# A change to a kernel

A Trainium2 kernel in Tile. Each change is traced through the code before it is run; then its result is given, and at the end why.

## The inputs

The reference program's inputs, by name, type and shape:

~~~text
x: float32 [16, 64, 64, 128]
L0_conv_wf0: float32 [128, 128]
L0_conv_uf0: float32 [128, 128]
L0_conv_bf0: float32 [128]
L0_conv_wf1: float32 [128, 128]
L0_conv_uf1: float32 [128, 128]
L0_conv_bf1: float32 [128]
L0_conv_wi: float32 [128, 128]
L0_conv_ui: float32 [128, 128]
L0_conv_bi: float32 [128]
L0_conv_wo: float32 [128, 128]
L0_conv_uo: float32 [128, 128]
L0_conv_bo: float32 [128]
L0_conv_wc: float32 [128, 128]
L0_conv_uc: float32 [128, 128]
L0_conv_bc: float32 [128]
L1_conv_in_w: float32 [512, 128]
L1_conv_conv_w: float32 [256, 4]
L1_conv_conv_b: float32 [256]
L1_conv_x_w: float32 [40, 256]
L1_conv_dt_w: float32 [256, 8]
L1_conv_dt_b: float32 [256]
L1_conv_A_log: float32 [256, 16]
L1_conv_D: float32 [256]
L1_conv_out_w: float32 [128, 256]
~~~

## The kernel

This version passes the check below.

~~~python
from contextlib import ExitStack
import concourse.bass as bass
import concourse.tile as tile
from concourse import mybir
from concourse._compat import with_exitstack
from concourse.masks import make_identity
F32 = mybir.dt.float32
AF = mybir.ActivationFunctionType
ALU = mybir.AluOpType
PSUM = bass.MemoryType.PSUM
DRAM = bass.MemoryType.DRAM
P = 128
B, HH, WW, C = 16, 64, 64, 128
L = HH * WW
GROUP = 4
GN_EPS = 1e-5
DI, NS, RANK, TAPS = 256, 16, 8, 4
NH = DI // P
NDBL = RANK + 2 * NS
T = 512
NCH = L // T
PAD = TAPS - 1
NB = T // P
HB = B // 2
GI = P // HB
def bc(ap, axis, n):
    ap = ap.unsqueeze(axis)
    shape = list(ap.shape)
    shape[axis] = n
    return ap.to_broadcast(shape)
@with_exitstack
def conv_preact_kernel(ctx: ExitStack, tc: tile.TileContext, a: dict):
    nc = tc.nc
    x, out = a["x"], a["out"]
    const = ctx.enter_context(tc.tile_pool(name="const", bufs=1))
    dram = ctx.enter_context(tc.tile_pool(name="dram", bufs=1, space=DRAM))
    x1 = dram.tile([B * L, C], F32, name="x1")
    ident = const.tile([P, P], F32, name="ident")
    make_identity(nc, ident)
    eps = const.tile([P, 1], F32, name="eps")
    nc.vector.memset(eps, GN_EPS)
    gavg = const.tile([P, P // GROUP, GROUP], F32, name="gavg")
    gsum = const.tile([P, P // GROUP], F32, name="gsum")
    nc.vector.tensor_reduce(
        gsum, ident.rearrange("p (g k) -> p g k", k=GROUP), mybir.AxisListType.X, ALU.add
    )
    nc.vector.tensor_scalar_mul(gavg, bc(gsum, 2, GROUP), 1.0 / GROUP)
    gavg = gavg.rearrange("p g k -> p (g k)")
    def group_norm(pool, psum, mv, n, tag):
        pm = psum.tile([P, n], F32, name=f"pm_{tag}", tag="misc")
        nc.tensor.matmul(pm, lhsT=gavg, rhs=mv[:, :, 0], start=True, stop=True)
        mean = pool.tile([P, n], F32, name=f"mean_{tag}", tag="gn_mean")
        nc.vector.tensor_copy(mean, pm)
        dev = pool.tile([P, n], F32, name=f"dev_{tag}", tag="gn_dev")
        nc.vector.tensor_sub(dev, mv[:, :, 0], mean)
        sq = pool.tile([P, n], F32, name=f"sq_{tag}", tag="gn_sq")
        nc.vector.tensor_mul(sq, dev, dev)
        nc.vector.tensor_add(sq, sq, mv[:, :, 1])
        pv = psum.tile([P, n], F32, name=f"pv_{tag}", tag="misc")
        nc.tensor.matmul(pv, lhsT=gavg, rhs=sq, start=True, stop=True)
        std = pool.tile([P, n], F32, name=f"std_{tag}", tag="gn_std")
        nc.scalar.activation(std, pv, AF.Sqrt, bias=eps)
        scale = pool.tile([P, n], F32, name=f"scale_{tag}", tag="gn_scale")
        nc.vector.reciprocal(scale, std)
        shift = pool.tile([P, n], F32, name=f"shift_{tag}", tag="gn_shift")
        nc.vector.scalar_tensor_tensor(shift, mean, -1.0, scale, ALU.mult, ALU.mult)
        return scale, shift
    layer0(tc, a, const, ident, group_norm, x, x1)
    layer1(tc, a, const, ident, group_norm, x1, out)
def layer0(tc, a, const, ident, group_norm, x, x1):
    nc = tc.nc
    gates = ["f0", "f1", "i", "o", "c"]
    with ExitStack() as ctx:
        wp = ctx.enter_context(tc.tile_pool(name="l0w", bufs=1))
        xp = ctx.enter_context(tc.tile_pool(name="l0x", bufs=8))
        gp = ctx.enter_context(tc.tile_pool(name="l0g", bufs=2))
        psum = ctx.enter_context(tc.tile_pool(name="l0p", bufs=3, space=PSUM))
        SB = 8
        mv = wp.tile([P, B, 2], F32, name="mv")
        for b in range(B):
            stats = gp.tile([P, NCH, 6], F32, name=f"stats_{b}", tag="stats")
            xb = x[b].rearrange("h w c -> (h w) c").rearrange("(p n) c -> p n c", p=P)
            for q in range(L // P // SB):
                xs = xp.tile([P, SB, C], F32, name=f"xs_{b}_{q}", tag="xs", bufs=4)
                nc.sync.dma_start(xs, xb[:, q * SB : (q + 1) * SB, :])
                for g in range(SB // NB):
                    pt = psum.tile([P, T], F32, name=f"ps_{b}_{q}_{g}", tag="misc")
                    for j in range(NB):
                        nc.tensor.transpose(pt[:, j * P : (j + 1) * P], xs[:, g * NB + j, :], ident)
                    nc.vector.bn_stats(stats[:, q * (SB // NB) + g, :], pt)
            nc.vector.bn_aggr(mv[:, b, :], stats.rearrange("p n s -> p (n s)"))
        w_sb = wp.tile([P, 5, C], F32, name="w_sb")
        u_sb = wp.tile([P, 5, C], F32, name="u_sb")
        b_sb = wp.tile([P, 5], F32, name="b_sb")
        for n, g in enumerate(gates):
            nc.scalar.dma_start(w_sb[:, n, :], a[f"L0_conv_w{g}"])
            nc.scalar.dma_start(u_sb[:, n, :], a[f"L0_conv_u{g}"])
            nc.scalar.dma_start(b_sb[:, n : n + 1], a[f"L0_conv_b{g}"].unsqueeze(1))
        scale, shift = group_norm(wp, psum, mv, B, "l0")
        state = {}
        for w in range(2):
            for s in "hc":
                for par in range(2):
                    t = wp.tile([P, HH + 1, HB], F32, name=f"{s}_{w}_{par}")
                    nc.vector.memset(t, 0.0)
                    state[s, w, par] = t
        def rows_of(t, w, k, i, m):
            return bass.AP(
                t.tensor,
                t.offset + w * HB * L * C + i * (WW - 1) * C + k * C,
                [[(WW - 1) * C, m], [L * C, HB], [1, C]],
            )
        def blocks_of(n):
            return [(g, min(GI, n - g * GI)) for g in range(-(-n // GI))]
        def load(k, w):
            lo, hi = max(0, k - (WW - 1)), min(HH - 1, k)
            n = hi - lo + 1
            nm = f"{k}_{w}"
            xl = xp.tile([P, T // P, C], F32, name=f"xl_{nm}", tag="xl")
            for g, m in blocks_of(n):
                nc.sync.dma_start(xl[: m * HB, g, :], rows_of(x, w, k, lo + g * GI, m))
            pt = psum.tile([P, T], F32, name=f"pt_{nm}", tag="misc")
            for g, m in blocks_of(n):
                r = m * HB
                nc.tensor.transpose(pt[:, g * P : g * P + r], xl[:r, g, :], ident[:r, :r])
            xn = gp.tile([P, HH, HB], F32, name=f"xn_{nm}", tag="xn", bufs=3)
            xv = xn[:, :n, :]
            nc.vector.tensor_mul(
                xv,
                pt[:, : n * HB].rearrange("p (i b) -> p i b", b=HB),
                bc(scale[:, w * HB : (w + 1) * HB], 1, n),
            )
            nc.vector.tensor_add(xv, xv, bc(shift[:, w * HB : (w + 1) * HB], 1, n))
            return k, w, lo, n, nm, xl, xv
        def cell(loaded):
            k, w, lo, n, nm, _, xv = loaded
            cols = n * HB
            hp, cp = state["h", w, (k + 1) % 2], state["c", w, (k + 1) % 2]
            hn, cn = state["h", w, k % 2], state["c", w, k % 2]
            up, left = slice(lo, lo + n), slice(lo + 1, lo + 1 + n)
            hs = gp.tile([P, HH, HB], F32, name=f"hs_{nm}", tag="hs")
            nc.vector.tensor_add(hs[:, :n, :], hp[:, up, :], hp[:, left, :])
            rec = [hp[:, up, :], hp[:, left, :]] + [hs[:, :n, :]] * 3
            act = []
            for gi, g in enumerate(gates):
                pg = psum.tile([P, T], F32, name=f"pg_{g}_{nm}", tag="gate", bufs=5)
                pgv = pg[:, :cols]
                nc.tensor.matmul(pgv, lhsT=w_sb[:, gi, :], rhs=xv, start=True, stop=False)
                nc.tensor.matmul(pgv, lhsT=u_sb[:, gi, :], rhs=rec[gi], start=False, stop=True)
                ag = gp.tile([P, HH, HB], F32, name=f"a_{g}_{nm}", tag=f"a_{g}")
                agv = ag[:, :n, :]
                nc.scalar.activation(
                    agv.rearrange("p i b -> p (i b)"),
                    pgv,
                    AF.Tanh if g == "c" else AF.Sigmoid,
                    bias=b_sb[:, gi : gi + 1],
                )
                act.append(agv)
            f0, f1, it, ot, cand = act
            nc.gpsimd.tensor_mul(f0, f0, cp[:, up, :])
            nc.vector.tensor_mul(f1, f1, cp[:, left, :])
            nc.vector.tensor_mul(it, it, cand)
            nc.vector.tensor_add(f0, f0, f1)
            nc.vector.tensor_add(cn[:, left, :], f0, it)
            nc.scalar.activation(cand, cn[:, left, :], AF.Tanh)
            nc.vector.tensor_mul(hn[:, left, :], ot, cand)
        def store(loaded):
            k, w, lo, n, nm, xl, _ = loaded
            hv = state["h", w, k % 2][:, lo + 1 : lo + 1 + n, :].rearrange("p i b -> p (i b)")
            ph = psum.tile([P, T // P, C], F32, name=f"ph_{nm}", tag="misc")
            for g, m in blocks_of(n):
                r = m * HB
                nc.tensor.transpose(ph[:r, g, :], hv[:, g * P : g * P + r], ident)
            full = n // GI
            if full:
                nc.vector.tensor_add(xl[:, :full, :], ph[:, :full, :], xl[:, :full, :])
            if n % GI:
                r = (n % GI) * HB
                nc.vector.tensor_add(xl[:r, full, :], ph[:r, full, :], xl[:r, full, :])
            for g, m in blocks_of(n):
                nc.scalar.dma_start(rows_of(x1, w, k, lo + g * GI, m), xl[: m * HB, g, :])
        steps = [(k, w) for k in range(HH + WW - 1) for w in range(2)]
        before, now = None, load(*steps[0])
        for n in range(len(steps)):
            after = load(*steps[n + 1]) if n + 1 < len(steps) else None
            cell(now)
            if before:
                store(before)
            before, now = now, after
        store(before)
def layer1(tc, a, const, ident, group_norm, x1, out):
    nc = tc.nc
    with ExitStack() as ctx:
        wp = ctx.enter_context(tc.tile_pool(name="l1w", bufs=1))
        xp = ctx.enter_context(tc.tile_pool(name="l1x", bufs=2))
        gp = ctx.enter_context(tc.tile_pool(name="l1g", bufs=2))
        cp = ctx.enter_context(tc.tile_pool(name="l1c", bufs=2))
        vp = ctx.enter_context(tc.tile_pool(name="l1v", bufs=1))
        sp = ctx.enter_context(tc.tile_pool(name="l1s", bufs=2))
        psum = ctx.enter_context(tc.tile_pool(name="l1p", bufs=2, space=PSUM))
        def halves(name, n):
            t = wp.tile([P, NH, n], F32, name=f"{name}_sb")
            src = a[f"L1_conv_{name}"]
            if len(src.shape) == 1:
                src = src.unsqueeze(1)
            nc.scalar.dma_start(t, src.rearrange("(h p) n -> p h n", p=P))
            return t
        in_wT = wp.tile([P, 2 * DI], F32, name="in_wT")
        nc.scalar.dma_start(in_wT, a["L1_conv_in_wT"])
        dt_wT = wp.tile([RANK, DI], F32, name="dt_wT")
        nc.scalar.dma_start(dt_wT, a["L1_conv_dt_wT"])
        x_wT = halves("x_wT", NDBL)
        out_wT = halves("out_wT", C)
        conv_w, conv_b = halves("conv_w", TAPS), halves("conv_b", 1)
        dt_b, dvec = halves("dt_b", 1), halves("D", 1)
        amat = halves("A_log", NS)
        nc.scalar.activation(amat, amat, AF.Exp)
        nc.vector.tensor_scalar_mul(amat, amat, -1.0)
        sel = wp.tile([NDBL, 2 * NS, P], F32, name="sel")
        nc.vector.tensor_copy(sel, bc(ident[:NDBL, RANK:NDBL], 2, P))
        xT = vp.tile([P, L], F32, name="xT")
        xpre = vp.tile([P, NH, L + 2 * PAD], F32, name="xpre")
        zs = vp.tile([P, NH, L], F32, name="zs")
        yf = vp.tile([P, NH, L], F32, name="yf")
        nc.vector.memset(xpre[:, :, :PAD], 0.0)
        nc.vector.memset(xpre[:, :, PAD + L :], 0.0)
        carry = wp.tile([P, 2, NH, NS], F32, name="carry")
        def tokens(t, b, c):
            r = b * L + c * T
            return t[r : r + T, :].rearrange("(j p) c -> p j c", p=P)
        def order(b):
            both = [[(0, c) for c in range(NCH)], [(1, c) for c in reversed(range(NCH))]]
            return both[b % 2] + both[1 - b % 2]
        norm = {}
        def read(b, c):
            if b not in norm:
                norm[b] = gp.tile([P, NCH, 6], F32, name=f"st_{b}", tag="stats")
            xl = xp.tile([P, NB, C], F32, name=f"xl_{b}_{c}", tag="xl")
            nc.sync.dma_start(xl, tokens(x1, b, c))
            pt = psum.tile([P, T], F32, name=f"pt_{b}_{c}", tag="misc")
            for j in range(NB):
                nc.tensor.transpose(pt[:, j * P : (j + 1) * P], xl[:, j, :], ident)
            nc.scalar.copy(xT[:, c * T : (c + 1) * T], pt)
            nc.vector.bn_stats(norm[b][:, c, :], xT[:, c * T : (c + 1) * T])
        def normal(b):
            mv = gp.tile([P, 1, 2], F32, name=f"mv_{b}", tag="mv")
            nc.vector.bn_aggr(mv[:, 0, :], norm[b].rearrange("p n s -> p (n s)"))
            norm[b] = group_norm(gp, psum, mv, 1, f"l1_{b}")
        def project(b, c):
            scale, shift = norm[b]
            sl = slice(c * T, (c + 1) * T)
            nc.vector.tensor_scalar(xT[:, sl], xT[:, sl], scale, shift, ALU.mult, ALU.add)
            for m in range(2 * NH):
                pp = psum.tile([P, T], F32, name=f"pp_{b}_{c}_{m}", tag="misc")
                nc.tensor.matmul(
                    pp, lhsT=in_wT[:, m * P : (m + 1) * P], rhs=xT[:, sl], start=True, stop=True
                )
                if m < NH:
                    nc.scalar.copy(xpre[:, m, PAD + c * T : PAD + (c + 1) * T], pp)
                else:
                    nc.scalar.activation(zs[:, m - NH, sl], pp, AF.Silu)
        def prepare(b, d, c, tiles):
            nm = f"{b}_{d}_{c}"
            xc = cp.tile([P, NH, T], F32, name=f"xc_{nm}", tag="xc")
            dbl = cp.tile([NDBL, T], F32, name=f"dbl_{nm}", tag="dbl")
            dt = cp.tile([P, NH, T], F32, name=f"dt_{nm}", tag="dt")
            dtx = cp.tile([P, NH, T], F32, name=f"dtx_{nm}", tag="dtx")
            tiles.update(xc=xc, dbl=dbl, dt=dt, dtx=dtx)
            acc = sp.tile([P, NH, T], F32, name=f"acc_{nm}", tag="acc", bufs=1)
            tap = sp.tile([P, NH, T], F32, name=f"tap_{nm}", tag="tap", bufs=1)
            for k in range(TAPS):
                t0 = c * T + (k if d == 0 else 2 * PAD - k)
                for h in range(NH):
                    nc.gpsimd.tensor_scalar(
                        (acc if k == 0 else tap)[:, h, :],
                        xpre[:, h, t0 : t0 + T],
                        conv_w[:, h, k : k + 1],
                        conv_b[:, h, :] if k == 0 else 0.0,
                        ALU.mult,
                        ALU.add,
                    )
                if k:
                    nc.gpsimd.tensor_add(acc, acc, tap)
                yield
            yield
            nc.scalar.activation(xc, acc, AF.Silu)
            yield
            pd = psum.tile([NDBL, T], F32, name=f"pd_{nm}", tag="misc")
            for h in range(NH):
                nc.tensor.matmul(
                    pd, lhsT=x_wT[:, h, :], rhs=xc[:, h, :], start=(h == 0), stop=(h == NH - 1)
                )
            nc.scalar.copy(dbl, pd)
            yield
            e = sp.tile([P, NH, T], F32, name=f"e_{nm}", tag="acc", bufs=1)
            u = sp.tile([P, NH, T], F32, name=f"u_{nm}", tag="tap", bufs=1)
            for h in range(NH):
                pv = psum.tile([P, T], F32, name=f"pv_{nm}_{h}", tag="misc")
                nc.tensor.matmul(
                    pv, lhsT=dt_wT[:, h * P : (h + 1) * P], rhs=dbl[:RANK, :], start=True, stop=True
                )
                nc.scalar.activation(e[:, h, :], pv, AF.Abs, bias=dt_b[:, h, :])
                nc.vector.tensor_scalar(dt[:, h, :], pv, dt_b[:, h, :], 0.0, ALU.add, ALU.max)
            yield
            nc.scalar.activation(e, e, AF.Exp, scale=-1.0)
            nc.gpsimd.tensor_scalar(u, e, 1.0, 1.0, ALU.mult, ALU.add)
            yield
            nc.scalar.activation(dtx, u, AF.Ln)
            nc.gpsimd.tensor_scalar(u, u, 1.0, -1.0, ALU.mult, ALU.add)
            nc.gpsimd.tensor_sub(e, e, u)
            yield
            nc.gpsimd.tensor_add(e, e, dtx)
            nc.gpsimd.tensor_add(dt, dt, e)
            yield
            yield
            yield
            nc.vector.tensor_mul(dtx, dt, xc)
            yield
            for h in range(NH):
                nc.gpsimd.tensor_scalar(
                    xc[:, h, :], xc[:, h, :], dvec[:, h, :], 0.0, ALU.mult, ALU.add
                )
        def scan(b, n, tiles, aside):
            d, c = order(b)[n]
            first, second = n % NCH == 0, n >= NCH
            nm = f"{b}_{d}_{c}"
            rev = slice(None, None, -1 if d else 1)
            last = 0 if d else T - 1
            py = [
                psum.tile([P, T], F32, name=f"py_{nm}_{h}", tag=f"py{h}", bufs=1) for h in range(NH)
            ]
            def rows(s):
                both = []
                for k, t in enumerate(("pb", "pc")):
                    pt = psum.tile([P, T], F32, name=f"{t}_{nm}_{s}", tag=t)
                    nc.tensor.matmul(
                        pt, lhsT=sel[:, k * NS + s, :], rhs=tiles["dbl"], start=True, stop=True
                    )
                    both.append(bc(pt, 1, NH))
                return both
            ahead = rows(0)
            for s in range(NS):
                brow, crow = ahead
                da = sp.tile([P, NH, T], F32, name=f"da_{nm}_{s}", tag="da")
                for h in range(NH):
                    nc.scalar.activation(
                        da[:, h, :], tiles["dt"][:, h, :], AF.Exp, scale=amat[:, h, s : s + 1]
                    )
                dbx = sp.tile([P, NH, T], F32, name=f"dbx_{nm}_{s}", tag="dbx", bufs=3)
                nc.vector.tensor_mul(dbx, tiles["dtx"], brow)
                hst = sp.tile([P, NH, T], F32, name=f"hst_{nm}_{s}", tag="hst")
                for h in range(NH):
                    nc.vector.tensor_tensor_scan(
                        hst[:, h, rev],
                        da[:, h, rev],
                        dbx[:, h, rev],
                        0.0 if first else carry[:, d, h, s : s + 1],
                        ALU.mult,
                        ALU.add,
                    )
                nc.gpsimd.tensor_copy(carry[:, d, :, s : s + 1], hst[:, :, last : last + 1])
                if s + 1 < NS:
                    ahead = rows(s + 1)
                nc.vector.tensor_mul(dbx, hst, crow)
                for h in range(NH):
                    nc.tensor.matmul(
                        py[h], lhsT=ident, rhs=dbx[:, h, :], start=(s == 0), stop=(s == NS - 1)
                    )
                aside(s)
            sl = slice(c * T, (c + 1) * T)
            y = yf[:, :, sl]
            for h in range(NH):
                if second:
                    nc.vector.tensor_add(y[:, h, :], y[:, h, :], py[h])
                else:
                    nc.scalar.copy(y[:, h, :], py[h])
            nc.gpsimd.tensor_add(y, y, tiles["xc"])
            if not second:
                return
            nc.gpsimd.tensor_mul(y, y, zs[:, :, sl])
            xr = xp.tile([P, NB, C], F32, name=f"xr_{nm}", tag="xr")
            nc.sync.dma_start(xr, tokens(x1, b, c))
            po = psum.tile([P, NB, C], F32, name=f"po_{nm}", tag="misc")
            for j in range(NB):
                for h in range(NH):
                    nc.tensor.matmul(
                        po[:, j, :],
                        lhsT=y[:, h, j * P : (j + 1) * P],
                        rhs=out_wT[:, h, :],
                        start=(h == 0),
                        stop=(h == NH - 1),
                    )
            nc.vector.tensor_add(xr, xr, po)
            nc.sync.dma_start(tokens(out, b, c), xr)
        def project_aside(b, n):
            if n == 0 and b > 0:
                project(b, order(b - 1)[-1][1])
            elif n > NCH and b + 1 < B:
                project(b + 1, order(b)[n - 1][1])
        def read_aside(b, n):
            if b + 1 < B:
                if 0 < n <= NCH:
                    read(b + 1, n - 1)
                if n == NCH:
                    normal(b + 1)
        for c in range(NCH):
            read(0, c)
        normal(0)
        for c in range(NCH):
            project(0, c)
        tiles = {}
        for _ in prepare(0, *order(0)[0], tiles):
            pass
        for b in range(B):
            for n in range(2 * NCH):
                following = {}
                parts = iter(())
                if (b, n) != (B - 1, 2 * NCH - 1):
                    nb, nn = (b, n + 1) if n + 1 < 2 * NCH else (b + 1, 0)
                    parts = prepare(nb, *order(nb)[nn], following)
                def aside(s):
                    if s == 1:
                        read_aside(b, n)
                    if s == 5:
                        project_aside(b, n)
                    next(parts, None)
                scan(b, n, tiles, aside)
                for _ in parts:
                    pass
                tiles = following
_TRANSPOSED = ["in_w", "x_w", "dt_w", "out_w"]
_SHAPE = (B, HH, WW, C)
def kernel(**inputs):
    import numpy as _np
    import concourse.bacc as _bacc
    from concourse.bass_utils import run_bass_kernel_spmd as _run
    nc = _bacc.Bacc("TRN2", target_bir_lowering=False, num_devices=1)
    arrays, args = {}, {}
    for name, v in inputs.items():
        v = _np.asarray(v)
        if name.removeprefix("L1_conv_") in _TRANSPOSED:
            name, v = name + "T", v.T
        v = _np.ascontiguousarray(v)
        arrays[f"in_{name}_dram"] = v
        args[name] = nc.dram_tensor(
            f"in_{name}_dram", v.shape, mybir.dt.from_np(v.dtype), kind="ExternalInput"
        ).ap()
    got = nc.dram_tensor("out_0_dram", (B * L, C), F32, kind="ExternalOutput").ap()
    args["out"] = got
    with tile.TileContext(nc) as tc:
        conv_preact_kernel(tc, args)
    r = _run(nc, [arrays], core_ids=[0])
    return r.results[0]["out_0_dram"].reshape(_SHAPE)
~~~

## The check

Each version is built for the chip and then run in the instruction-level simulator with its race detector on. The run must end, and the outputs must be finite and agree with the reference within bounds. A version can fail by a data race, a semaphore race, a deadlock, NaN or inf, wrong values, a read of memory that it has not written, or a refusal by the build. The simulator fills memory that was never written with NaN and refuses most reads of bytes that still belong to an earlier tile. Tile gives a tile its slot at its first write; tiles of one tag take their slots in the order in which the code first writes them, while other ready work may be reordered; a deadlock over slots is found when the kernel is built.

## Change 1, to the kernel above

~~~diff
--- before.py
+++ after.py
@@ -197,7 +197,8 @@
         cp = ctx.enter_context(tc.tile_pool(name="l1c", bufs=2))
         vp = ctx.enter_context(tc.tile_pool(name="l1v", bufs=1))
         sp = ctx.enter_context(tc.tile_pool(name="l1s", bufs=2))
-        psum = ctx.enter_context(tc.tile_pool(name="l1p", bufs=2, space=PSUM))
+        dp = ctx.enter_context(tc.tile_pool(name="l1d", bufs=3, space=DRAM))
+        psum = ctx.enter_context(tc.tile_pool(name="l1p", bufs=1, space=PSUM))
         def halves(name, n):
             t = wp.tile([P, NH, n], F32, name=f"{name}_sb")
             src = a[f"L1_conv_{name}"]
@@ -211,223 +212,376 @@
         nc.scalar.dma_start(dt_wT, a["L1_conv_dt_wT"])
         x_wT = halves("x_wT", NDBL)
         out_wT = halves("out_wT", C)
-        conv_w, conv_b = halves("conv_w", TAPS), halves("conv_b", 1)
+        conv_b = halves("conv_b", 1)
         dt_b, dvec = halves("dt_b", 1), halves("D", 1)
         amat = halves("A_log", NS)
         nc.scalar.activation(amat, amat, AF.Exp)
         nc.vector.tensor_scalar_mul(amat, amat, -1.0)
-        sel = wp.tile([NDBL, 2 * NS, P], F32, name="sel")
-        nc.vector.tensor_copy(sel, bc(ident[:NDBL, RANK:NDBL], 2, P))
-        xT = vp.tile([P, L], F32, name="xT")
-        xpre = vp.tile([P, NH, L + 2 * PAD], F32, name="xpre")
-        zs = vp.tile([P, NH, L], F32, name="zs")
+        wk = wp.tile([P, TAPS, DI], F32, name="wk")
+        cw = sp.tile([P, NH, T], F32, name="cw", tag="hst", bufs=3)
+        cwv = cw.rearrange("p h t -> p (h t)")[:, : DI * TAPS]
+        cw_src = a["L1_conv_conv_w"]
+        nc.scalar.dma_start(cwv, bass.AP(cw_src.tensor, cw_src.offset, [[0, P], [1, DI * TAPS]]))
+        for k in range(TAPS):
+            nc.vector.tensor_mul(
+                wk[:, k, :], in_wT[:, :DI], cwv.rearrange("p (d k) -> p k d", k=TAPS)[:, k, :]
+            )
+        sel = wp.tile([NDBL, NS, P], F32, name="sel")
+        nc.vector.tensor_copy(sel, bc(ident[:NDBL, RANK + NS : NDBL], 2, P))
+        xT = []
+        for i in range(2):
+            t = vp.tile([P, L + 2 * PAD], F32, name=f"xT{i}")
+            nc.vector.memset(t[:, :PAD], 0.0)
+            nc.vector.memset(t[:, PAD + L :], 0.0)
+            xT.append(t)
         yf = vp.tile([P, NH, L], F32, name="yf")
-        nc.vector.memset(xpre[:, :, :PAD], 0.0)
-        nc.vector.memset(xpre[:, :, PAD + L :], 0.0)
         carry = wp.tile([P, 2, NH, NS], F32, name="carry")
         def tokens(t, b, c):
             r = b * L + c * T
             return t[r : r + T, :].rearrange("(j p) c -> p j c", p=P)
-        def order(b):
-            both = [[(0, c) for c in range(NCH)], [(1, c) for c in reversed(range(NCH))]]
-            return both[b % 2] + both[1 - b % 2]
+        order = [(0, c) for c in range(NCH)] + [(1, c) for c in reversed(range(NCH))]
+        NP = len(order)
+        CG = 4
+        POOL_C = (1, 4, 7, 9, 11, 13)
+        def misc(name):
+            return psum.tile([P, T], F32, name=name, tag="misc")
         norm = {}
-        def read(b, c):
+        raw = {}
+        def read_load(b, c):
+            xl = xp.tile([P, NB, C], F32, name=f"xl_{b}_{c}", tag="xl")
+            nc.sync.dma_start(xl, tokens(x1, b, c))
+            raw[b, c] = xl
+        def read_turn(b, c):
             if b not in norm:
                 norm[b] = gp.tile([P, NCH, 6], F32, name=f"st_{b}", tag="stats")
-            xl = xp.tile([P, NB, C], F32, name=f"xl_{b}_{c}", tag="xl")
-            nc.sync.dma_start(xl, tokens(x1, b, c))
-            pt = psum.tile([P, T], F32, name=f"pt_{b}_{c}", tag="misc")
+            xl = raw.pop((b, c))
+            pt = misc(f"pt_{b}_{c}")
             for j in range(NB):
                 nc.tensor.transpose(pt[:, j * P : (j + 1) * P], xl[:, j, :], ident)
-            nc.scalar.copy(xT[:, c * T : (c + 1) * T], pt)
-            nc.vector.bn_stats(norm[b][:, c, :], xT[:, c * T : (c + 1) * T])
+            dst = xT[b % 2][:, PAD + c * T : PAD + (c + 1) * T]
+            nc.scalar.copy(dst, pt)
+            nc.vector.bn_stats(norm[b][:, c, :], dst)
         def normal(b):
             mv = gp.tile([P, 1, 2], F32, name=f"mv_{b}", tag="mv")
             nc.vector.bn_aggr(mv[:, 0, :], norm[b].rearrange("p n s -> p (n s)"))
             norm[b] = group_norm(gp, psum, mv, 1, f"l1_{b}")
-        def project(b, c):
+        def normalise(b, c):
             scale, shift = norm[b]
-            sl = slice(c * T, (c + 1) * T)
-            nc.vector.tensor_scalar(xT[:, sl], xT[:, sl], scale, shift, ALU.mult, ALU.add)
-            for m in range(2 * NH):
-                pp = psum.tile([P, T], F32, name=f"pp_{b}_{c}_{m}", tag="misc")
+            dst = xT[b % 2][:, PAD + c * T : PAD + (c + 1) * T]
+            nc.scalar.activation(dst, dst, AF.Identity, bias=shift, scale=scale)
+        class Pass:
+            def __init__(self, b, n):
+                self.b, self.n = b, n
+                self.d, self.c = order[n]
+                self.second = n >= NCH
+                self.first = n % NCH == 0
+                self.nm = f"{b}_{n}"
+                self.rev = slice(None, None, -1 if self.d else 1)
+                self.last = 0 if self.d else T - 1
+                self.brow, self.crow, self.h, self.hc, self.da, self.dbx = {}, {}, {}, {}, {}, {}
+                self.pc = {}
+                self.summed = 0
+                self.py = None
+            def conv(self, h):
+                if h == 0:
+                    self.xc = cp.tile([P, NH, T], F32, name=f"xc_{self.nm}", tag="xc")
+                pp = misc(f"pp_{self.nm}_{h}")
+                for k in range(TAPS):
+                    t0 = self.c * T + (k if self.d == 0 else 2 * PAD - k)
+                    nc.tensor.matmul(
+                        pp,
+                        lhsT=wk[:, k, h * P : (h + 1) * P],
+                        rhs=xT[self.b % 2][:, t0 : t0 + T],
+                        start=(k == 0),
+                        stop=(k == TAPS - 1),
+                    )
+                nc.scalar.activation(self.xc[:, h, :], pp, AF.Identity, bias=conv_b[:, h, :])
+            def gate(self, h):
+                if not self.second:
+                    return
+                if h == 0:
+                    self.z = cp.tile([P, NH, T], F32, name=f"z_{self.nm}", tag="z", bufs=1)
+                pp = misc(f"pz_{self.nm}_{h}")
+                t0 = PAD + self.c * T
                 nc.tensor.matmul(
-                    pp, lhsT=in_wT[:, m * P : (m + 1) * P], rhs=xT[:, sl], start=True, stop=True
+                    pp,
+                    lhsT=in_wT[:, (NH + h) * P : (NH + h + 1) * P],
+                    rhs=xT[self.b % 2][:, t0 : t0 + T],
+                    start=True,
+                    stop=True,
                 )
-                if m < NH:
-                    nc.scalar.copy(xpre[:, m, PAD + c * T : PAD + (c + 1) * T], pp)
+                nc.scalar.copy(self.z[:, h, :], pp)
+            def silu(self):
+                nc.scalar.activation(self.xc, self.xc, AF.Silu)
+                if self.second:
+                    nc.scalar.activation(self.z, self.z, AF.Silu)
+            def xproj(self):
+                pd = psum.tile([NDBL, T], F32, name=f"pd_{self.nm}", tag="misc")
+                for h in range(NH):
+                    nc.tensor.matmul(
+                        pd,
+                        lhsT=x_wT[:, h, :],
+                        rhs=self.xc[:, h, :],
+                        start=(h == 0),
+                        stop=(h == NH - 1),
+                    )
+                self.dbl = cp.tile([NDBL, T], F32, name=f"dbl_{self.nm}", tag="dbl")
+                nc.scalar.copy(self.dbl, pd)
+                self.dram = dp.tile([2 * NS, T], F32, name=f"rows_{self.nm}", tag="rows")
+                nc.sync.dma_start(self.dram, self.dbl[RANK:NDBL, :])
+            def spread(self, row, n):
+                src = bass.AP(
+                    self.dram.tensor, self.dram.offset + row * T, [[0, P], [T, n], [1, T]]
+                )
+                if row < NS:
+                    t = sp.tile([P, n, T], F32, name=f"br_{self.nm}_{row}", tag="br", bufs=3)
+                    for i in range(n):
+                        self.brow[row + i] = t[:, i, :]
                 else:
-                    nc.scalar.activation(zs[:, m - NH, sl], pp, AF.Silu)
-        def prepare(b, d, c, tiles):
-            nm = f"{b}_{d}_{c}"
-            xc = cp.tile([P, NH, T], F32, name=f"xc_{nm}", tag="xc")
-            dbl = cp.tile([NDBL, T], F32, name=f"dbl_{nm}", tag="dbl")
-            dt = cp.tile([P, NH, T], F32, name=f"dt_{nm}", tag="dt")
-            dtx = cp.tile([P, NH, T], F32, name=f"dtx_{nm}", tag="dtx")
-            tiles.update(xc=xc, dbl=dbl, dt=dt, dtx=dtx)
-            acc = sp.tile([P, NH, T], F32, name=f"acc_{nm}", tag="acc", bufs=1)
-            tap = sp.tile([P, NH, T], F32, name=f"tap_{nm}", tag="tap", bufs=1)
-            for k in range(TAPS):
-                t0 = c * T + (k if d == 0 else 2 * PAD - k)
+                    t = sp.tile([P, n, T], F32, name=f"cr_{self.nm}_{row}", tag="cr", bufs=3)
+                    for i in range(n):
+                        self.crow[row - NS + i] = t[:, i, :]
+                nc.sync.dma_start(t, src)
+            def dtproj(self, h):
+                if h == 0:
+                    self.dt = cp.tile([P, NH, T], F32, name=f"dt_{self.nm}", tag="dt")
+                pv = misc(f"pv_{self.nm}_{h}")
+                nc.tensor.matmul(
+                    pv,
+                    lhsT=dt_wT[:, h * P : (h + 1) * P],
+                    rhs=self.dbl[:RANK, :],
+                    start=True,
+                    stop=True,
+                )
+                nc.scalar.activation(self.dt[:, h, :], pv, AF.Identity, bias=dt_b[:, h, :])
+            def softplus(self):
+                nc.scalar.activation(self.dt, self.dt, AF.Softplus)
+            def times(self, h):
+                if h == 0:
+                    self.dtx = cp.tile([P, NH, T], F32, name=f"dtx_{self.nm}", tag="dtx")
+                pv = misc(f"pt_{self.nm}_{h}")
+                nc.scalar.copy(pv, self.dt[:, h, :])
+                nc.vector.tensor_mul(self.dtx[:, h, :], pv, self.xc[:, h, :])
+            def decay(self, s):
                 for h in range(NH):
-                    nc.gpsimd.tensor_scalar(
-                        (acc if k == 0 else tap)[:, h, :],
-                        xpre[:, h, t0 : t0 + T],
-                        conv_w[:, h, k : k + 1],
-                        conv_b[:, h, :] if k == 0 else 0.0,
+                    t = psum.tile([P, T], F32, name=f"da_{self.nm}_{s}_{h}", tag="da", bufs=3)
+                    nc.scalar.activation(
+                        t, self.dt[:, h, :], AF.Exp, scale=amat[:, h, s : s + 1]
+                    )
+                    self.da[s, h] = t
+            def drive(self, s):
+                t = sp.tile([P, NH, T], F32, name=f"dbx_{self.nm}_{s}", tag="dbx", bufs=3)
+                nc.gpsimd.tensor_mul(t, self.dtx, bc(self.brow.pop(s), 1, NH))
+                self.dbx[s] = t
+            def scan(self, s):
+                t = sp.tile([P, NH, T], F32, name=f"hst_{self.nm}_{s}", tag="hst", bufs=3)
+                dbx = self.dbx.pop(s)
+                for h in range(NH):
+                    nc.vector.tensor_tensor_scan(
+                        t[:, h, self.rev],
+                        self.da.pop((s, h))[:, self.rev],
+                        dbx[:, h, self.rev],
+                        0.0 if self.first else carry[:, self.d, h, s : s + 1],
                         ALU.mult,
                         ALU.add,
                     )
-                if k:
-                    nc.gpsimd.tensor_add(acc, acc, tap)
-                yield
-            yield
-            nc.scalar.activation(xc, acc, AF.Silu)
-            yield
-            pd = psum.tile([NDBL, T], F32, name=f"pd_{nm}", tag="misc")
-            for h in range(NH):
-                nc.tensor.matmul(
-                    pd, lhsT=x_wT[:, h, :], rhs=xc[:, h, :], start=(h == 0), stop=(h == NH - 1)
+                self.h[s] = t
+            def keep(self, s):
+                nc.scalar.copy(
+                    carry[:, self.d, :, s : s + 1], self.h[s][:, :, self.last : self.last + 1]
                 )
-            nc.scalar.copy(dbl, pd)
-            yield
-            e = sp.tile([P, NH, T], F32, name=f"e_{nm}", tag="acc", bufs=1)
-            u = sp.tile([P, NH, T], F32, name=f"u_{nm}", tag="tap", bufs=1)
-            for h in range(NH):
-                pv = psum.tile([P, T], F32, name=f"pv_{nm}_{h}", tag="misc")
-                nc.tensor.matmul(
-                    pv, lhsT=dt_wT[:, h * P : (h + 1) * P], rhs=dbl[:RANK, :], start=True, stop=True
-                )
-                nc.scalar.activation(e[:, h, :], pv, AF.Abs, bias=dt_b[:, h, :])
-                nc.vector.tensor_scalar(dt[:, h, :], pv, dt_b[:, h, :], 0.0, ALU.add, ALU.max)
-            yield
-            nc.scalar.activation(e, e, AF.Exp, scale=-1.0)
-            nc.gpsimd.tensor_scalar(u, e, 1.0, 1.0, ALU.mult, ALU.add)
-            yield
-            nc.scalar.activation(dtx, u, AF.Ln)
-            nc.gpsimd.tensor_scalar(u, u, 1.0, -1.0, ALU.mult, ALU.add)
-            nc.gpsimd.tensor_sub(e, e, u)
-            yield
-            nc.gpsimd.tensor_add(e, e, dtx)
-            nc.gpsimd.tensor_add(dt, dt, e)
-            yield
-            yield
-            yield
-            nc.vector.tensor_mul(dtx, dt, xc)
-            yield
-            for h in range(NH):
-                nc.gpsimd.tensor_scalar(
-                    xc[:, h, :], xc[:, h, :], dvec[:, h, :], 0.0, ALU.mult, ALU.add
-                )
-        def scan(b, n, tiles, aside):
-            d, c = order(b)[n]
-            first, second = n % NCH == 0, n >= NCH
-            nm = f"{b}_{d}_{c}"
-            rev = slice(None, None, -1 if d else 1)
-            last = 0 if d else T - 1
-            py = [
-                psum.tile([P, T], F32, name=f"py_{nm}_{h}", tag=f"py{h}", bufs=1) for h in range(NH)
-            ]
-            def rows(s):
-                both = []
-                for k, t in enumerate(("pb", "pc")):
-                    pt = psum.tile([P, T], F32, name=f"{t}_{nm}_{s}", tag=t)
+            def crow_psum(self, s):
+                if s in POOL_C:
+                    return
+                t = psum.tile([P, T], F32, name=f"pc_{self.nm}_{s}", tag="pc", bufs=2)
+                nc.tensor.matmul(t, lhsT=sel[:, s, :], rhs=self.dbl, start=True, stop=True)
+                self.pc[s] = t
+            def out_of(self, s):
+                t = sp.tile([P, NH, T], F32, name=f"hc_{self.nm}_{s}", tag="hc", bufs=3)
+                if s in POOL_C:
+                    nc.gpsimd.tensor_mul(t, self.h.pop(s), bc(self.crow.pop(s), 1, NH))
+                else:
+                    nc.vector.tensor_mul(t, self.h.pop(s), bc(self.pc.pop(s), 1, NH))
+                self.hc[s] = t
+            def sums(self, s):
+                sl = slice(self.c * T, (self.c + 1) * T)
+                if self.py is None:
+                    self.py = [
+                        psum.tile([P, T], F32, name=f"py_{self.nm}_{h}", tag=f"py{h}")
+                        for h in range(NH)
+                    ]
+                    if self.second:
+                        for h in range(NH):
+                            nc.tensor.matmul(
+                                self.py[h], lhsT=ident, rhs=yf[:, h, sl], start=True, stop=False
+                            )
+                hc = self.hc.pop(s)
+                for h in range(NH):
                     nc.tensor.matmul(
-                        pt, lhsT=sel[:, k * NS + s, :], rhs=tiles["dbl"], start=True, stop=True
-                    )
-                    both.append(bc(pt, 1, NH))
-                return both
-            ahead = rows(0)
-            for s in range(NS):
-                brow, crow = ahead
-                da = sp.tile([P, NH, T], F32, name=f"da_{nm}_{s}", tag="da")
+                        self.py[h],
+                        lhsT=ident,
+                        rhs=hc[:, h, :],
+                        start=(self.summed == 0 and not self.second),
+                        stop=(self.summed == NS - 1),
+                    )
+                self.summed += 1
+            def finish(self):
+                sl = slice(self.c * T, (self.c + 1) * T)
+                if self.second:
+                    self.y = cp.tile([P, NH, T], F32, name=f"y_{self.nm}", tag="y", bufs=1)
                 for h in range(NH):
-                    nc.scalar.activation(
-                        da[:, h, :], tiles["dt"][:, h, :], AF.Exp, scale=amat[:, h, s : s + 1]
-                    )
-                dbx = sp.tile([P, NH, T], F32, name=f"dbx_{nm}_{s}", tag="dbx", bufs=3)
-                nc.vector.tensor_mul(dbx, tiles["dtx"], brow)
-                hst = sp.tile([P, NH, T], F32, name=f"hst_{nm}_{s}", tag="hst")
-                for h in range(NH):
-                    nc.vector.tensor_tensor_scan(
-                        hst[:, h, rev],
-                        da[:, h, rev],
-                        dbx[:, h, rev],
-                        0.0 if first else carry[:, d, h, s : s + 1],
+                    py = self.py[h]
+                    nc.vector.scalar_tensor_tensor(
+                        py if self.second else yf[:, h, sl],
+                        self.xc[:, h, :],
+                        dvec[:, h, :],
+                        py,
                         ALU.mult,
                         ALU.add,
                     )
-                nc.gpsimd.tensor_copy(carry[:, d, :, s : s + 1], hst[:, :, last : last + 1])
-                if s + 1 < NS:
-                    ahead = rows(s + 1)
-                nc.vector.tensor_mul(dbx, hst, crow)
+                    if self.second:
+                        nc.vector.tensor_mul(self.y[:, h, :], py, self.z[:, h, :])
+            def residual(self):
+                self.xr = xp.tile([P, NB, C], F32, name=f"xr_{self.nm}", tag="xr")
+                nc.sync.dma_start(self.xr, tokens(x1, self.b, self.c))
+            def project(self):
+                po = misc(f"po_{self.nm}")
                 for h in range(NH):
                     nc.tensor.matmul(
-                        py[h], lhsT=ident, rhs=dbx[:, h, :], start=(s == 0), stop=(s == NS - 1)
-                    )
-                aside(s)
-            sl = slice(c * T, (c + 1) * T)
-            y = yf[:, :, sl]
-            for h in range(NH):
-                if second:
-                    nc.vector.tensor_add(y[:, h, :], y[:, h, :], py[h])
-                else:
-                    nc.scalar.copy(y[:, h, :], py[h])
-            nc.gpsimd.tensor_add(y, y, tiles["xc"])
-            if not second:
-                return
-            nc.gpsimd.tensor_mul(y, y, zs[:, :, sl])
-            xr = xp.tile([P, NB, C], F32, name=f"xr_{nm}", tag="xr")
-            nc.sync.dma_start(xr, tokens(x1, b, c))
-            po = psum.tile([P, NB, C], F32, name=f"po_{nm}", tag="misc")
-            for j in range(NB):
-                for h in range(NH):
-                    nc.tensor.matmul(
-                        po[:, j, :],
-                        lhsT=y[:, h, j * P : (j + 1) * P],
-                        rhs=out_wT[:, h, :],
+                        po,
+                        lhsT=out_wT[:, h, :],
+                        rhs=self.y[:, h, :],
                         start=(h == 0),
                         stop=(h == NH - 1),
                     )
-            nc.vector.tensor_add(xr, xr, po)
-            nc.sync.dma_start(tokens(out, b, c), xr)
-        def project_aside(b, n):
-            if n == 0 and b > 0:
-                project(b, order(b - 1)[-1][1])
-            elif n > NCH and b + 1 < B:
-                project(b + 1, order(b)[n - 1][1])
-        def read_aside(b, n):
-            if b + 1 < B:
-                if 0 < n <= NCH:
-                    read(b + 1, n - 1)
-                if n == NCH:
-                    normal(b + 1)
-        for c in range(NCH):
-            read(0, c)
-        normal(0)
-        for c in range(NCH):
-            project(0, c)
-        tiles = {}
-        for _ in prepare(0, *order(0)[0], tiles):
-            pass
-        for b in range(B):
-            for n in range(2 * NCH):
-                following = {}
-                parts = iter(())
-                if (b, n) != (B - 1, 2 * NCH - 1):
-                    nb, nn = (b, n + 1) if n + 1 < 2 * NCH else (b + 1, 0)
-                    parts = prepare(nb, *order(nb)[nn], following)
-                def aside(s):
-                    if s == 1:
-                        read_aside(b, n)
-                    if s == 5:
-                        project_aside(b, n)
-                    next(parts, None)
-                scan(b, n, tiles, aside)
-                for _ in parts:
-                    pass
-                tiles = following
+                self.o = cp.tile([P, T], F32, name=f"o_{self.nm}", tag="o", bufs=1)
+                nc.scalar.copy(self.o, po)
+            def store(self):
+                po = misc(f"pr_{self.nm}")
+                for j in range(NB):
+                    nc.tensor.transpose(
+                        po[:, j * P : (j + 1) * P], self.o[:, j * P : (j + 1) * P], ident
+                    )
+                nc.vector.tensor_add(
+                    self.xr, self.xr, po.rearrange("p (j c) -> p j c", c=C)
+                )
+                nc.sync.dma_start(tokens(out, self.b, self.c), self.xr)
+        passes = [Pass(b, n) for b in range(B) for n in range(NP)]
+        units = [(p, s) for p in range(len(passes)) for s in range(NS)]
+        def slot(p, s):
+            cur = passes[p] if p >= 0 else None
+            nxt = passes[p + 1] if p + 1 < len(passes) else None
+            prv = passes[p - 1] if p > 0 else None
+            if nxt:
+                if s == 0:
+                    nxt.conv(0)
+                elif s == 2:
+                    nxt.conv(1)
+                elif s == 4:
+                    nxt.gate(0)
+                elif s == 5:
+                    nxt.gate(1)
+                    nxt.silu()
+                elif s == 7:
+                    nxt.xproj()
+                elif s == 8:
+                    nxt.dtproj(0)
+                elif s == 9:
+                    nxt.dtproj(1)
+                    nxt.softplus()
+                elif s == 11:
+                    nxt.times(0)
+                elif s == 12:
+                    nxt.times(1)
+            if prv and prv.second:
+                if s == 4:
+                    prv.residual()
+                elif s == 6:
+                    prv.project()
+                elif s == 10:
+                    prv.store()
+            if cur:
+                b, n = cur.b, cur.n
+                if b + 1 < B:
+                    if n < NCH:
+                        if s == 1:
+                            read_load(b + 1, n)
+                        if s == 13:
+                            read_turn(b + 1, n)
+                    else:
+                        if n == NCH and s == 1:
+                            normal(b + 1)
+                        if s == 3:
+                            normalise(b + 1, n - NCH)
+        def spreads(p, s):
+            if not 0 <= p < len(passes):
+                return
+            q = passes[p]
+            if s in (-7, -6, 2, 6):
+                q.spread({-7: 0, -6: CG, 2: 2 * CG, 6: 3 * CG}[s], CG)
+            for i, r in enumerate(POOL_C):
+                if s == r - 5:
+                    q.spread(NS + r, 1)
+        with tc.manual_schedule():
+            for c in range(NCH):
+                read_load(0, c)
+                read_turn(0, c)
+            normal(0)
+            for c in range(NCH):
+                normalise(0, c)
+            for s in range(NS):
+                slot(-1, s)
+                spreads(0, s - NS)
+            first = passes[0]
+            first.drive(0)
+            first.drive(1)
+            first.decay(0)
+            def at(u):
+                return (passes[units[u][0]], units[u][1]) if 0 <= u < len(units) else (None, 0)
+            waiting = []
+            for u in range(len(units) + 4):
+                q, s = at(u)
+                q1, s1 = at(u - 1)
+                if q:
+                    q.crow_psum(s)
+                if q1:
+                    q1.keep(s1)
+                qn, sn = at(u + 1)
+                if qn:
+                    qn.decay(sn)
+                if q1 and s1 in POOL_C:
+                    q1.out_of(s1)
+                qd, sd = at(u + 2)
+                if q:
+                    q.scan(s)
+                if q1 and s1 not in POOL_C:
+                    q1.out_of(s1)
+                if qd:
+                    qd.drive(sd)
+                if q1:
+                    lag = 2 if s1 in POOL_C else 1
+                    if s1 == 0:
+                        lag = 3
+                    waiting.append((max(u + lag, waiting[-1][0] if waiting else 0), q1, s1))
+                while waiting and waiting[0][0] <= u:
+                    _, qy, sy = waiting.pop(0)
+                    qy.sums(sy)
+                    if qy.summed == NS:
+                        qy.finish()
+                if q:
+                    p = units[u][0]
+                    slot(p, s)
+                    spreads(p, s)
+                    spreads(p + 1, s - NS)
+            while waiting:
+                _, qy, sy = waiting.pop(0)
+                qy.sums(sy)
+                if qy.summed == NS:
+                    qy.finish()
+            end = passes[-1]
+            end.residual()
+            end.project()
+            end.store()
 _TRANSPOSED = ["in_w", "x_w", "dt_w", "out_w"]
 _SHAPE = (B, HH, WW, C)
 def kernel(**inputs):
~~~

### Trace

1. Hunks in the diff's order.
   - Pools: adds DRAM pool `dp` (bufs 3); `l1p` PSUM default becomes 1.
   - Weights: `conv_w` goes; `wk` holds input projection times tap; `cw` borrows tag "hst"; `sel` keeps only the C rows.
   - State: `xT` becomes two padded buffers; `xpre` and `zs` go.
   - Order: `order` is fixed, forward then backward; `POOL_C` names six states.
   - Reading: `read_load`, `read_turn`, `normalise` replace `read` and `project`.
   - Class `Pass`: tags xc, z, dbl, dt, dtx, y, o, br, cr, dbx, hst, hc; PSUM misc, da, pc, py0, py1.
   - Driver: `tc.manual_schedule()` around `slot`, `spreads` and the unit loop.

2. PSUM banks. misc 1, "da" 3, "pc" 2, py0 1 and py1 1 make 8. Each tile is at most 512 fp32, one bank. The eight banks are exactly used.

3. SBUF per partition, in KiB: const about 1.2; l1w about 16.8 (wk 4, sel 8, in_wT 2, the rest small); l1x 8; l1g about 0.8; l1c xc 8, dbl 4, dt 8, dtx 8, z 4, y 4, o 2 = 38; l1v about 32.1 + 32; l1s hst 12, br 24, cr 6, dbx 12, hc 12 = 66. The total is near 195, against the roughly 208 usable that the Trainium skill gives under "SBUF — State Buffer". It fits by about 13.

4. Folded convolution. `cwv` reads d*TAPS+k over 1024 elements, and the tile has NH*T = 1024. `wk[:, k, :]` is in_wT[c,d]*conv_w[d,k]. The input projection has no bias, so zero pads in `xT` give the zeros that `xpre` had. Offsets `k` and `2 * PAD - k` are the former ones. The values agree.

5. `xT` double buffer. `read_turn(b + 1, n)` runs at n = 0..7, s = 13; `normal` at n = 8, s = 1; `normalise` at n = 8..15, s = 3. The first reader of batch b+1 is `nxt.conv(0)` at n = 15, s = 0, on chunk 0, normalised at n = 8. The last reader of the other buffer is the gate of n = 15, issued during n = 14. Writers precede readers.

6. Operands. `scan` takes `da` from PSUM and `dbx` from SBUF; `finish` gives `scalar_tensor_tensor` one PSUM tensor, `py`, and the product with z has one too. `drive` and the Pool branch of `out_of` read SBUF only, since `brow` and `crow` are spread by DMA. `times` writes fp32 PSUM from ScalarE. The Trainium skill's function list neither confirms nor excludes `AF.Softplus`; that stays open.

7. br slots, 3. Pass p, rows 0..3, is spread at (p-1, 9) and needs the group of rows 4..7 of p-1, last used by `drive(7)` at s = 5. Rows 12..15 at (p, 6) need rows 0..3, freed at s = 1. cr: r = 9 at s = 4 needs r = 1, read at s = 2; r = 13 at s = 8 needs r = 7, read in that same trip before `spreads`. Neither ring stalls for ever.

8. When does `finish(p)` come? Unit (p,15) becomes `q1` at u = 16p+16, state 15 is not in `POOL_C`, so `lag` is 1 and it is due at u = 16p+17. States 13 and 14 are both due at 16p+16, so the queue is not pushed later. `finish(p)` is therefore issued in trip (p+1, s=1), after `scan` of (p+1, 1).

9. "da" slots, 3, two tiles per unit. At trip u `qn.decay(sn)` wants a fourth tile for its second half. It waits for VectorE's `scan` of u, half 0, whose `da` was written a trip earlier and whose `dbx` comes from Pool two trips earlier. ScalarE waits on VectorE, which needs nothing later from ScalarE. It proceeds.

10. xc slots, 2. `nxt.conv(0)` at (p+1, 0) makes xc of p+2 and needs xc of p, last read in `finish(p)` one trip later. ScalarE stalls. Does `finish(p)` need ScalarE work after this point? VectorE first does `scan(p+1, 1)`, whose decays were issued earlier in the same trip as the conv; hst needs `keep(p, 14)`, already past. `sums(p, 15)` on TensorE needs no new misc tile before it. The stall resolves.

11. z slots, 1. `self.z = cp.tile(..., tag="z", bufs=1)` with `nxt.gate(0)` at s = 4. z of pass 8 (b = 0, first `second` pass) is written at trip (7, 4). z of pass 9 is first written by `nc.scalar.copy(self.z[:, h, :], pp)` at trip (8, 4), u = 132. The slot is free only after the last read of z of pass 8, `nc.vector.tensor_mul(self.y[:, h, :], py, self.z[:, h, :])` in `finish(8)`, u = 145.

12. Can VectorE reach u = 145 while ScalarE waits at u = 132? At u = 132 `qn.decay(sn)` has issued decay(8, 5). decay(8, 6) is issued at u = 133, behind the blocked copy on ScalarE. `scan(6)` needs that tile, `sums` of 6 to 15 need the scans, and `finish` needs `summed == NS`. So the copy waits for `finish(8)`, which waits for decays queued behind the copy: a cycle.

13. Could another order break it? Freely reordered work could put the decays first, and they need neither misc nor z. But the loop sits inside `with tc.manual_schedule():`, whose body is not printed; its name and the hand-interleaved loop indicate that written order per engine is kept. The Trainium skill's PSUM page states that ScalarE's queue is strict FIFO, so once emitted so, the copy cannot be passed.

14. Remaining single-slot tags. y is written at (p+1, 1) and read by `project` at (p+1, 6), before the next `finish`; o is written at 6 and read at 10. Each is free before its next first write. dt, dtx and dbl with 2 slots have ended their older use before s = 7..11 of the following pass. Only z overlaps.

15. Weighing. The z cycle arises in the first batch and on every schedule that keeps ScalarE's written order. It is a slot deadlock, so it should be found at the build, before any value exists. The open points are Softplus support and whether manual scheduling could still let decays pass the copy. The forecast is a deadlock over tag "z".

Verdict before the run: it deadlocks (chance of passing: 13 in 100).

### Result

The version deadlocked.

~~~text
DeadlockException: Deadlock detected!
Tile dbx_0_8_9_17080 (needed by I-17081, InstTensorTensor from kernel.py::374) is waiting for a slot of tag 'dbx' of pool 'l1s' (bufs=3); all of that tag's slots are held by dbx_0_8_6_17013, dbx_0_8_7_17043, dbx_0_8_8_17064.
Tile z_0_9_17025 (needed by I-17028, InstTensorCopy from kernel.py::313) is waiting for a slot of tag 'z' of pool 'l1c' (bufs=1); all of that tag's slots are held by z_0_8_16684.
Tile pz_0_9_1_17047 (needed by I-17048, InstMatmult from kernel.py::306) is waiting for a slot of tag 'misc' of pool 'l1p' (bufs=1); all of that tag's slots are held by pz_0_9_0_17026.
If the tiles on a line above must be live at the same time, raise bufs= for their tag or give some of them another tag.
  line 604, in kernel: with tile.TileContext(nc) as tc:
~~~

## Trying a fix

Steps 11 and 12 found this: z_0_9 waits while z_0_8 holds the only slot of tag 'z'. The waits for pz_0_9_1 (tag 'misc') and dbx_0_8_9 (tag 'dbx') follow from the blocked ScalarE copy. Two passes' z overlap, so a second slot is needed.

~~~diff
--- before.py
+++ after.py
@@ -301,5 +301,5 @@
                     return
                 if h == 0:
-                    self.z = cp.tile([P, NH, T], F32, name=f"z_{self.nm}", tag="z", bufs=1)
+                    self.z = cp.tile([P, NH, T], F32, name=f"z_{self.nm}", tag="z", bufs=2)
                 pp = misc(f"pz_{self.nm}_{h}")
                 t0 = PAD + self.c * T
~~~

With two slots z_0_9 is written beside z_0_8. z of pass 10 comes at (9, 4), three trips after finish(8) at (9, 1), so two suffice. The slot adds 4 KiB, about 199 by step 3's total, under 208. Tags y and o end their use before their next first write, and xc stalls without a cycle. The main remaining risk is AF.Softplus, or a race or wrong value that the deadlock hid. Chance of passing: 77 in 100.

The patched version passed the check.

The run confirms that a second slot ends the deadlock and that `AF.Softplus` passes; no hidden race or wrong value showed. The patched version was not run on a chip. It cures the fault without added ordering: all of the change and its overlap stay, at the price of 4 KiB per partition. Another place, untested, is to keep one slot and issue both gates and the Silu of `z` in their own pass, after the previous pass's `finish` at s = 1.

## Why change 1 failed

The rule comes from the message and code: where written order per engine is kept, as under `tc.manual_schedule()`, a slot's next first write must not stand, on its engine, before work that the last read of the old tile needs. In the first kernel `zs` was one persistent tile with a column range per chunk, written through `zs[:, m - NH, sl]`, so a new chunk's gate had no slot to wait for.

On a chip. The build stops while the instructions are being ordered, so no program exists and nothing reaches a chip.

The trace in hindsight. The verdict before the run was right, and by the real cause. Steps 11 and 12 decided it, and their trip numbers recount correctly.

Step 14's "Only z overlaps" holds for the tags of pool `l1c` that the step names, but would be false if read over all tags. By step 10's count, `xc` of pass p+2 is asked for at (p+1, 0) while `xc` of p is released at (p+1, 1); that stall does resolve, and the patched version passed with it in place.

The single `misc` slot, which also stops TensorE, was not followed into the cycle. Step 13 inferred the meaning of `manual_schedule`, whose body is not printed; the message is consistent with the inference. `AF.Softplus`, left open in step 6, stands in the patched version.

To carry over. When a hand-ordered software pipeline makes the next pass's tile during the current pass, compare the trip of that tile's first write with the trip of the old tile's last read. If the slots do not cover the gap, check whether the last read depends on work queued behind that write on the same engine.
